# A change to a kernel

A Trainium2 kernel in raw Bass. Each change is traced through the code before it is run; then its result is given, and at the end why.

## The inputs

From the reference program:

~~~python
kernel_name = 'mk_flamingo_gated_d4_seqx_r8_bd17b5'
~~~

The reference program's inputs, by name, type and shape:

~~~text
x: float32 [32, 128, 128]
ctx_1024: float32 [32, 77, 128]
mask_BxSxS2_if1: int32 [32, 128, 77]
g_xattn: float32 [4]
g_ffn: float32 [4]
L0_xattn_W: float32 [128, 256]
L0_xattn_b: float32 [128]
L0_ffn_w_gate: float32 [384, 128]
L0_ffn_w_up: float32 [384, 128]
L0_ffn_w_down: float32 [128, 384]
L1_xattn_in_proj_weight: float32 [384, 128]
L1_xattn_in_proj_bias: float32 [384]
L1_xattn_out_w: float32 [128, 128]
L1_xattn_out_b: float32 [128]
L1_ffn_Wp: float32 [128, 128]
L1_ffn_sim_matrix: float32 [8, 128]
L1_ffn_temperature: float32 []
L1_ffn_W1: float32 [8, 128, 512]
L1_ffn_b1: float32 [8, 512]
L1_ffn_W2: float32 [8, 512, 128]
L1_ffn_b2: float32 [8, 128]
L2_xattn_Wq: float32 [128, 128]
L2_xattn_Wkv: float32 [128, 256]
L2_xattn_Wproj: float32 [128, 128]
L2_xattn_q_gamma: float32 [8]
L2_xattn_k_gamma: float32 [8]
L2_ffn_W1: float32 [128, 512]
L2_ffn_b1: float32 [512]
L2_ffn_quantum_phases: float32 [512]
L2_ffn_quantum_weights_real: float32 [512]
L2_ffn_quantum_weights_imag: float32 [512]
L2_ffn_W2: float32 [512, 128]
L2_ffn_b2: float32 [128]
L3_xattn_Wq: float32 [128, 128]
L3_xattn_Wk: float32 [128, 128]
L3_xattn_Wv: float32 [128, 128]
L3_xattn_Wo: float32 [128, 128]
L3_xattn_bo: float32 [128]
L3_ffn_gate_w: float32 [16, 128]
L3_ffn_Wg: float32 [16, 512, 128]
L3_ffn_Wu: float32 [16, 512, 128]
L3_ffn_Wd: float32 [16, 128, 512]
L3_ffn_Sg: float32 [256, 128]
L3_ffn_Su: float32 [256, 128]
L3_ffn_Sd: float32 [128, 256]
~~~

## The kernel

This version passes the check below. Parts that the changes do not touch are left out, as marked.

~~~python
from contextlib import ExitStack
import concourse.bass as bass
from concourse import mybir
F32 = mybir.dt.float32
BF16 = mybir.dt.bfloat16
I32 = mybir.dt.int32
I16 = mybir.dt.int16
ALU = mybir.AluOpType
ACT = mybir.ActivationFunctionType
X = mybir.AxisListType.X
RMAX = bass.bass_isa.ReduceOp.max
P = 128
D = 128
NT = 32
KEYS = 77
HEADS = 16
HD = D // HEADS
GROUPS = 4
HG = HEADS // GROUPS
NTOK = NT * P
BLK = 512
# ... lines 22 to 34 left out
    def one(self, name):
        self.made.append(self.nc.alloc_semaphore(f"{self.stage}_{name}"))
        return self.made[-1]
# ... lines 38 to 49 left out
class Norm:
    CHUNKS = (4, 4, 8, 8, 8)
    def __init__(self, nc, ctx, t, stage, s, dst, who, bank=0, ring=True, banks=2, chunks=CHUNKS, like=None, ready=False, rows=None):
        self.t, self.dst, self.who, self.bank, self.ring, self.banks = t, dst, who, bank, ring, banks
        self.at = [slice(sum(chunks[:c]), sum(chunks[:c + 1])) for c in range(len(chunks))]
        self.ready = ready
        self.stat, self.var_ready, self.rooted, self.recip, self.scaled = (
            s.one("stat"), s.one("var_ready"), s.one("rooted"), s.one("recip"), s.one("scaled"))
        self.normed = {e: s.one(f"normed_{e}") for e in sorted(set(who))}
        self.turned, self.kept = s.one("turned"), s.one("kept")
        self.rows, self.ranked = rows, s.one("ranked")
# ... lines 61 to 65 left out
        else:
            self.st = ctx.enter_context(nc.sbuf_tensor(stage + "_st", [P, NT, 6], F32))
            self.mv = ctx.enter_context(nc.sbuf_tensor(stage + "_mv", [P, NT, 2], F32))
        self.rstd = ctx.enter_context(nc.sbuf_tensor(stage + "_rstd", [P, NT], F32))
        self.shift = ctx.enter_context(nc.sbuf_tensor(stage + "_shift", [P, NT], F32))
    def chunk_of(self, b):
        return next(c for c, at in enumerate(self.at) if at.stop >= (b + 1) * TB)
# ... lines 73 to 75 left out
        at = self.at[c]
# ... lines 77 to 84 left out
        at = self.at[c]
# ... lines 86 to 89 left out
        at = self.at[c]
# ... lines 91 to 97 left out
    def centre(self, eng, e, b):
# ... lines 99 to 101 left out
        for i in range(TB):
            if self.who[i] == e:
                n = b * TB + i
                xb, rstd, shift = self.t["x"][:, n * P:(n + 1) * P], self.rstd[:, n:n + 1], self.shift[:, n:n + 1]
# ... lines 106 to 110 left out
    def turn(self, pe, b):
        for sem in self.normed.values():
            pe.wait_ge(sem, b + 1)
        if b >= self.banks:
            pe.wait_ge(self.kept, b - self.banks + 1)
        for i in range(TB):
            ins = pe.transpose(self.t["ps"][:, self.bank + b % self.banks, i * P:(i + 1) * P], self.dst(b * TB + i), self.t["ident"][:])
        ins.then_inc(self.turned, 1)
# ... lines 119 to 123 left out
def concat_linear(nc, t, d):
    WB = 32
    NW = 9 * P // WB
    with ExitStack() as ctx:
        s = Sems(nc, ctx, "l0x")
        norm = Norm(nc, ctx, t, "l0x", s, two_blocks(t["stage"]), ("pool", "pool", "pool", "act"))
        loads, summed, mean_ready, mixed, mixed_kept, linear, residual = (
            s.one("loads"), s.one("summed"), s.one("mean_ready"), s.one("mixed"), s.one("mixed_kept"), s.one("linear"), s.one("residual"))
        mix_clear, weights, w_steps = s.one("mix_clear"), s.one("weights"), s.one("w_steps")
# ... lines 133 to 137 left out
        ps, w = t["ps"], t["wstat"]
# ... lines 139 to 159 left out
        def _(v):
# ... lines 161 to 165 left out
            def add(b):
                if b == 0:
                    v.wait_ge(gates, 1)
                v.wait_ge(linear, b + 1)
                xb = t["x"][:, b * BLK:(b + 1) * BLK]
                v.scalar_tensor_tensor(xb, ps[:, 2 + b % 4, :], t["gate"][:, 0:1], xb, ALU.mult, ALU.add).then_inc(residual, 1)
# ... lines 172 to 207 left out
        def _(pool):
# ... lines 209 to 235 left out
            spread = t["to_features"][:].rearrange("p b (h d) -> p b h d", d=HD)
# ... lines 237 to 245 left out
        def _(pe):
            def context():
                pe.wait_ge(loads, 32)
                pe.wait_ge(mean_ready, 1)
                pe.matmul(ps[0:NT, 6, 0:D], ctx_sum[:], w[:, 128:256], start=True, stop=False)
                pe.matmul(ps[0:NT, 6, 0:D], t["ones"][0:1, 0:NT], t["row"][0:1, 0:D], start=False, stop=True).then_inc(mixed, 1)
            def linears(b):
# ... lines 253 to 257 left out
                for i in range(TB):
# ... lines 259 to 261 left out
                    ins = pe.matmul(dst, t["ident"][:, n:n + 1].broadcast_to([P, P]), mix[:], start=False, stop=True)
                ins.then_inc(linear, 1)
            pe.wait_ge(pool_steps, FIRST_CONSTS)
            norm.turn(pe, 0)
            norm.turn(pe, 1)
            context()
            for b in range(NBLK):
                linears(b)
                if b + 2 < NBLK:
                    norm.turn(pe, b + 2)
        @block.scalar
        def _(sc):
            sc.wait_ge(gates_here, 32)
            sc.activation(t["gate"][:], t["graw"][:], ACT.Tanh).then_inc(gates, 1)
# ... lines 276 to 278 left out
            for b in range(NBLK):
# ... lines 280 to 282 left out
                if b == 1:
                    sc.wait_ge(mixed, 1)
                    sc.wait_ge(mix_clear, 1)
                    sc.activation(mix[0:NT, :], ps[0:NT, 6, 0:D], ACT.Copy).then_inc(mixed_kept, 1)
# ... lines 287 to 290 left out
def norm_project(nc, t, d, layer, bias_qk=False, row_any=None):
    CH = 8
    NCH = NT // CH
    with ExitStack() as ctx:
        s = Sems(nc, ctx, layer + "np")
        stat, var_ready, rooted, recip, ranked, scaled, normed = (
            s.one("stat"), s.one("var_ready"), s.one("rooted"), s.one("recip"), s.one("ranked"),
            s.one("scaled"), s.one("normed"))
        turned, kept, q_made, q_kept = s.one("turned"), s.one("kept"), s.one("q_made"), s.one("q_kept")
        ps, w = t["ps"], t["wstat"]
        st = ctx.enter_context(nc.sbuf_tensor(layer + "_np_st", [P, NT, 6], F32))
        mv = ctx.enter_context(nc.sbuf_tensor(layer + "_np_mv", [P, NT, 2], F32))
        rstd = ctx.enter_context(nc.sbuf_tensor(layer + "_np_rstd", [P, NT], F32))
        shift = ctx.enter_context(nc.sbuf_tensor(layer + "_np_shift", [P, NT], F32))
        xn = [ctx.enter_context(nc.sbuf_tensor(f"{layer}_np_xn{p}", [P, BLK], F32)) for p in range(2)]
        block = ctx.enter_context(nc.Block())
        @block.vector
        def _(v):
# ... lines 309 to 314 left out
            def scales(c):
                at = slice(c * CH, (c + 1) * CH)
                v.wait_ge(rooted, c + 1)
                v.reciprocal(rstd[:, at], rstd[:, at]).then_inc(recip, 1)
                v.wait_ge(recip, c + 1)
# ... lines 320 to 322 left out
                v.scalar_tensor_tensor(shift[:, at], mv[:, at, 0], -1.0, rstd[:, at], ALU.mult, ALU.mult).then_inc(scaled, 1)
# ... lines 324 to 329 left out
        def _(pool):
            for b in range(NBLK):
                pool.wait_ge(scaled, b * TB // CH + 1)
                if b >= 2:
                    pool.wait_ge(turned, b - 1)
                for i in range(TB):
                    n = b * TB + i
                    ins = pool.tensor_scalar(xn[b % 2][:, i * P:(i + 1) * P], t["x"][:, n * P:(n + 1) * P], rstd[:, n:n + 1], shift[:, n:n + 1],
                                             ALU.mult, ALU.add)
                ins.then_inc(normed, 1)
        @block.tensor
        def _(pe):
            def turn(b):
                pe.wait_ge(normed, b + 1)
                if b >= 2:
                    pe.wait_ge(kept, b - 1)
                for i in range(TB):
                    ins = pe.transpose(ps[:, b % 2, i * P:(i + 1) * P], xn[b % 2][:, i * P:(i + 1) * P], t["ident"][:])
                ins.then_inc(turned, 1)
# ... lines 349 to 353 left out
            for b in range(NBLK + 1):
                if b < NBLK:
                    turn(b)
                if b >= 1:
                    query(b - 1)
        @block.scalar
        def _(sc):
            bias = lambda i: dict(bias=t["cols"][:, i:i + 1]) if bias_qk else {}
            fn = ACT.Identity if bias_qk else ACT.Copy
            def root(c):
                at = slice(c * CH, (c + 1) * CH)
                sc.wait_ge(var_ready, (c + 1) * CH)
                sc.activation(rstd[:, at], mv[:, at, 1], ACT.Sqrt, bias=t["eps_ln"][:]).then_inc(rooted, 1)
            def turn(b):
                sc.wait_ge(turned, b + 1)
                sc.activation(t["xnT"][:, b * BLK:(b + 1) * BLK], ps[:, b % 2, :], ACT.Copy).then_inc(kept, 1)
            def query(b):
                sc.wait_ge(q_made, b + 1)
                sc.activation(t["xnT"][:, b * BLK:(b + 1) * BLK], ps[:, 2 + b % 2, :], fn, **bias(0)).then_inc(q_kept, 1)
            root(0)
            for b in range(NBLK + 1):
                if b % 2 == 0 and b // 2 + 1 < NCH:
                    root(b // 2 + 1)
                if b < NBLK:
                    turn(b)
# ... lines 379 to 396 stand in the diff
        stat, var_ready, st = s.one("stat"), s.one("var_ready"), ctx.enter_context(nc.sbuf_tensor(layer + "_st", [P, 2, 6], F32))
        ps, w = t["ps"], t["wstat"]
        scale = float(HD) ** -0.5
# ... lines 400 to 413 stand in the diff
            return slice(GK * g + L * c, GK * g + min(L * c + L, GK))
# ... lines 415 to 421 stand in the diff
                for c, row, key, n in FROM:
                    sp.dma_start(vrows[j % 2][row:row + n, c, :], t["vall"][key:key + n, j * MV * P:(j + 1) * MV * P]).then_inc(v_here[j % 2], 16)
        @block.gpsimd
        def _(pool):
            def keys(n):
                if n >= 2:
                    pool.wait_ge(scored, n - 1)
                pool.tensor_tensor(kblk[n % 2][:].rearrange("p (h k) -> p h k", k=KEYS),
                                   t["kT"][:, n * KEYS:(n + 1) * KEYS].unsqueeze(1).broadcast_to([P, HG, KEYS]),
                                   t["groupmask"][:].unsqueeze(2).broadcast_to([P, HG, KEYS]), ALU.mult).then_inc(kblk_ready, 1)
            def values(n):
                if n >= 2:
                    pool.wait_ge(heads_made, n - 1)
                j = n // MV
# ... lines 436 to 451 stand in the diff
            keys(1)
            step = Chain(pool, mask_step)
            step(pool.memset(own_head[:], 1.0))
            step(pool.affine_select(out=own_head[:], in_=own_head[:], compare_op=ALU.is_ge, fill=0.0, base=0,
                                    pattern=[[L, PIECES], [-KEYS, HG]], channel_multiplier=1))
            step(pool.affine_select(out=own_head[:], in_=own_head[:], compare_op=ALU.is_ge, fill=0.0, base=KEYS - 1,
                                    pattern=[[-L, PIECES], [KEYS, HG]], channel_multiplier=-1))
# ... lines 459 to 480 stand in the diff
                pe.wait_ge(kblk_ready, n + 1)
                if n >= 1:
                    pe.wait_ge(shifted, n)
                if masked:
                    for g in range(GROUPS):
                        pe.matmul(ps[:, 2 + g, 0:GK].rearrange("p (h k) -> p h k", k=KEYS), t["identb"][:],
                                  t["maskall"][:, n * KEYS:(n + 1) * KEYS].unsqueeze(1).broadcast_to([P, HG, KEYS]), start=True, stop=False)
                for g in range(GROUPS):
                    rows = slice(32 * g, 32 * g + 32)
# ... lines 490 to 576 stand in the diff
                v.wait_ge(scored, n + 1)
                v.tensor_reduce(rowmax[n % 2][:].rearrange("p (b h) -> p b h", h=HG), scores, X, ALU.max).then_inc(maxed, 1)
# ... lines 579 to 594 stand in the diff
                v.wait_ge(residual, n + 1)
                if n >= 2:
                    v.wait_ge(var_ready, n - 1)
                v.bn_stats(st[:, n % 2, :], t["x"][:, n * P:(n + 1) * P]).then_inc(stat, 1)
# ... lines 599 to 627 stand in the diff
    C = 3
    W = C * BLK
    EARLY = 2
    BY_ACT = 3
    QMAX = 32767.0
    with ExitStack() as ctx:
        s = Sems(nc, ctx, "l0f")
        norm = Norm(nc, ctx, t, "l0f", s, two_blocks(t["stage"]), ("pool", "pool", "pool", "act"))
        steps, own_max, all_max, w_turned, w_kept, x_ready, scales = (
            s.one(n) for n in ("steps", "own_max", "all_max", "w_turned", "w_kept", "x_ready", "scales"))
        gate_made, gate_kept, up_made, up_kept, gate_q, sig_made, sig_whole = (
            s.one(n) for n in ("gate_made", "gate_kept", "up_made", "up_kept", "gate_q", "sig_made", "sig_whole"))
        h_made, h_q, h_q_act, up_q, o_made, found, o_raised, o_ready, down_made, residual, magic_ready, reduced = (
            s.one(n) for n in ("h_made", "h_q", "h_q_act", "up_q", "o_made", "found", "o_raised", "o_ready", "down_made", "residual", "magic_ready", "reduced"))
        after = Norm(nc, ctx, t, "l0f_after", Sems(nc, ctx, "l0f_after"), two_blocks(t["stage"]), ("pool", "pool", "pool", "act"), bank=4, chunks=(TB,) * NBLK, like=norm)
        q_made, q_kept = s.one("q_made"), s.one("q_kept")
        ps, wraw, wT = t["ps"], t["l0f_wraw"], t["l0f_wT"]
        def sb(name, shape, dt=F32):
            return ctx.enter_context(nc.sbuf_tensor("l0f_" + name, shape, dt))
        up, gate = t["l0f_up"], sb("gate", [P, NBLK * W])
        kT, vall, w_later = up[:, 0:NT * KEYS], up[0:KEYS, NT * KEYS:NT * KEYS + NT * P], t["wstat"]
        loads, kl_made, kl_kept, vl_made, vl_kept = s.one("loads"), s.one("kl_made"), s.one("kl_kept"), s.one("vl_made"), s.one("vl_kept")
        FIRST = 2 * NTOK // W
        qg_more, qu_more = (sb(f"{n}_more", [P, (NBLK - FIRST) * W], I16) for n in ("qg", "qu"))
# ... lines 652 to 661 left out
        def whole(j):
            return at(gate[:].bitcast(I32), j)
        def col(k, i):
            return qs[:, 6 * k + i:6 * k + i + 1]
        XS, GATE, H, UP, O = range(5)
        @block.sync
        def _(sp):
            sp.dma_start(w_later[:, 0:512], d[f"{later}_W"]).then_inc(loads, 16)
            sp.dma_start(t["cols"][:, 0:3], d[f"{later}_bqkv"]).then_inc(loads, 16)
        @block.vector
        def _(v):
            step = Chain(v, steps)
            def maximum(k, j, a):
                v.tensor_reduce(maxes[:, k * NBLK + j:k * NBLK + j + 1], a, X, ALU.max, apply_absolute_value=True).then_inc(reduced, 1)
            def overall(k, so_far):
                v.wait_ge(reduced, so_far)
                v.tensor_reduce(col(k, 0), maxes[:, k * NBLK:(k + 1) * NBLK], X, ALU.max).then_inc(own_max, 1)
            def highest(k, n):
                v.wait_ge(all_max, n)
                v.tensor_reduce(col(k, 1), ps[:, 6, 0:P], X, ALU.max).then_inc(found, 1)
# ... lines 682 to 691 left out
            def quantise_x(b):
                xb = t["xnT"][:, b * BLK:(b + 1) * BLK]
                step(v.tensor_scalar(xb, xb, col(XS, 3), MAGIC, ALU.mult, ALU.add))
                v.tensor_scalar(xb, xb, MAGIC, col(XS, 2), ALU.subtract, ALU.mult).then_inc(x_ready, 1)
            def gate_max(j):
                v.wait_ge(gate_kept, j + 1)
                maximum(GATE, j, at(gate, j))
# ... lines 699 to 701 left out
            def quantise_gate(j):
                v.tensor_scalar(qg(j), at(gate, j), col(GATE, 3), None, ALU.mult).then_inc(gate_q, 1)
            def times_sigmoid(j):
                v.wait_ge(sig_whole, j + 1)
                v.scalar_tensor_tensor(at(gate, j), whole(j), 65535.0, qg(j), ALU.min, ALU.mult).then_inc(h_made, 1)
            def h_max(j):
                v.wait_ge(h_made, j + 1)
                maximum(H, j, at(gate, j))
            def quantise_h(j):
                v.tensor_scalar(qg(j), at(gate, j), col(H, 3), None, ALU.mult).then_inc(h_q, 1)
            def times_up(j):
# ... lines 713 to 717 left out
                v.tensor_tensor(at(gate, j), qg(j), qu(j), ALU.mult).then_inc(o_made, 1)
            def o_max(j):
                v.wait_ge(o_made, j + 1)
                maximum(O, j, at(gate, j))
            def raise_o(b):
                v.tensor_scalar(at(gate, b), at(gate, b), col(O, 3), MAGIC, ALU.mult, ALU.add).then_inc(o_raised, 1)
            def add(b):
                v.wait_ge(down_made, b + 1)
                xb = t["x"][:, b * BLK:(b + 1) * BLK]
                v.scalar_tensor_tensor(xb, ps[:, b % 4, :], col(O, 5), xb, ALU.mult, ALU.add).then_inc(residual, 1)
# ... lines 728 to 747 left out
            step(v.tensor_scalar(col(H, 4), col(GATE, 2), 1.0 / 65536.0, None, ALU.mult))
            step(v.tensor_scalar(col(H, 5), col(H, 4), 1.0 / QMAX, None, ALU.mult))
# ... lines 750 to 777 left out
            step(v.tensor_scalar(col(O, 5), col(O, 2), t["gate"][:, gate_at:gate_at + 1], None, ALU.mult))
# ... lines 779 to 794 left out
        def _(sc):
            def keep_gate(j):
                sc.wait_ge(gate_made, j + 1)
                sc.activation(at(gate, j), ps[:, 3 * (j % 2):3 * (j % 2) + 3, :], ACT.Copy).then_inc(gate_kept, 1)
            def keep_up(j):
                sc.wait_ge(up_made, j + 1)
                sc.activation(at(up, j), ps[:, 3 * (j % 2):3 * (j % 2) + 3, :], ACT.Copy).then_inc(up_kept, 1)
# ... lines 802 to 941 left out
def route_scores(nc, t, d, stage, E, norm):
    with ExitStack() as ctx:
        s = Sems(nc, ctx, stage + "r")
        rows = t["own_rows"]
        ln = Norm(nc, ctx, t, stage + "r", s, lambda n: rows[:, n, 0:D], ("pool", "pool", "pool", "dve" if norm else "act"), ring=False, ready=True)
        loads, steps, sq_ready, norm_ready, vec_ready, vec_turned, vec_kept, both_made, both_kept = (
# ... lines 948 to 950 left out
        ps, w = t["ps"], t["wstat"]
# ... lines 952 to 1086 left out
def top_two(nc, t, E, gate_at):
    with ExitStack() as ctx:
        s = Sems(nc, ctx, "top2")
        steps, rank_ready, shifted, exp_ready = s.one("steps"), s.one("rank_ready"), s.one("shifted"), s.one("exp_ready")
        def sb(name, shape):
            return ctx.enter_context(nc.sbuf_tensor("top2_" + name, shape, F32))
        rank, work, best = (sb(n, [P, NT, E]) for n in ("rank", "work", "best"))
        one, two = t["hots"]
        v1, v2, first, p1, p2 = (sb(n, [P, NT]) for n in ("v1", "v2", "first", "p1", "p2"))
        sc_ = t["scores"][:, :, 0:E]
        wide = lambda a: a[:].unsqueeze(2).broadcast_to([P, NT, E])
# ... lines 1098 to 1118 left out
            step(v.tensor_scalar(p1[:], p1[:], t["gate"][:, gate_at:gate_at + 1], None, ALU.mult))
# ... lines 1120 to 1126 left out
def token_layer(nc, u, d, E, K, gate_at, out):
# ... lines 1128 to 1136 left out
    W, R, AHEAD = 3, 4, 4
# ... lines 1138 to 1140 left out
    with ExitStack() as ctx:
        s = Sems(nc, ctx, "topk")
        steps, shifted, exp_ready, probs_ready, seg_turned, counted, summed, spread_ready, spread = (
# ... lines 1144 to 1150 left out
        loads, gate_made, up_made, gelu_ready, up_kept, h_ready, down_made, out_kept, added, x_stored, rows_stored = (
# ... lines 1152 to 1157 left out
        def sb(name, shape, dt=F32):
            return ctx.enter_context(nc.sbuf_tensor("topk_" + name, shape, dt))
        def sbs(name, shape, n, dt=F32):
            return [sb(f"{name}{p}", shape, dt) for p in range(n)]
        score, reset, rows = sb("score", [P, E, NT]), u["reset"], u["own_rows"]
        top, total = sb("top", [P, NT]), sb("total", [P, NT])
# ... lines 1164 to 1170 left out
        tri, ones = sb("tri", [P, P], BF16), sb("ones", [P, P], BF16)
# ... lines 1172 to 1187 left out
        ps, ident = u["ps"], u["ident"]
        gate = u["gate"][:, gate_at:gate_at + 1]
# ... lines 1190 to 1199 left out
        weights = rows[:, :, D:D + E].rearrange("p n e -> p e n")
        mask_e = u["to_heads"][:, P - HEADS:P]
        block = ctx.enter_context(nc.Block())
        cols = lambda b: slice(b * BLK, (b + 1) * BLK)
        wide = dict(channel_multiplier=0, allow_small_or_imprecise_dtypes=True)
# ... lines 1205 to 1231 left out
            step(pool.tensor_copy(ones[:], u["ones"][:]))
# ... lines 1233 to 1242 left out
            def add(b):
                pool.wait_ge(out_kept, b + 1)
                pool.tensor_tensor(u["x"][:, cols(b)], u["x"][:, cols(b)], shared[b % 2][:], ALU.add).then_inc(added, 1)
# ... lines 1246 to 1282 left out
        def _(sc):
# ... lines 1284 to 1295 left out
            def keep_out(b):
                sc.wait_ge(down_made, b + 1)
                if b >= 2:
                    sc.wait_ge(added, b - 1)
                sc.activation(shared[b % 2][:], ps[:, 2 + b % 2, :], ACT.Copy, scale=gate).then_inc(out_kept, 1)
# ... lines 1301 to 1460 left out
        def _(v):
# ... lines 1462 to 1549 left out
            def weigh(g):
                v.wait_ge(x_down, g + 1)
                if g >= 2:
                    v.wait_ge(y_added, 16 * TB * (g - 1))
                v.scalar_tensor_tensor(y[g % 2], ps[:, 4 + g % 2, :].rearrange("p (i d) -> p i d", d=D), gate,
                                       xg[g % R][:, :, D + g:D + g + 1].broadcast_to([P, TB, D]), ALU.mult, ALU.mult).then_inc(y_ready, 1)
# ... lines 1556 to 1590 left out
def slot_lists(nc, u, stage, E, NG, two_choices):
    G = u["G"]
    GS = G * P
    RW = D if two_choices else D + E
# ... lines 1595 to 1597 left out
    with ExitStack() as ctx:
# ... lines 1599 to 1604 left out
        def sb(name, shape, dt=F32):
            return ctx.enter_context(nc.sbuf_tensor(f"{stage}_slots_{name}", shape, dt))
        rows, zero = u["own_rows"], sb("zero", [P, RW])
# ... lines 1608 to 1623 left out
        ps = u["ps"]
        sel = u["sel"]
        flat = lambda a: a[:].rearrange("p e n -> p (e n)")
        W = E * NT
        block = ctx.enter_context(nc.Block())
        wide = dict(channel_multiplier=0, allow_small_or_imprecise_dtypes=True)
# ... lines 1630 to 1647 left out
            sp.dma_start(by_tile(u["rows"][NTOK:NTOK + BLK, :]), zero[:].unsqueeze(1).broadcast_to([P, TB, RW])).then_inc(stored, 16)
            sp.dma_start(by_tile(u["rows"][0:NTOK, :]), rows[:]).then_inc(stored, 16)
# ... lines 1650 to 1727 left out
def chosen_experts(nc, u, d, stage, E, NG, C):
    G = u["G"]
    GS = G * P
    W = 3
# ... lines 1732 to 1735 left out
    with ExitStack() as ctx:
# ... lines 1737 to 1741 left out
        ps = u["ps"]
        def sbs(name, shape, n):
            return [ctx.enter_context(nc.sbuf_tensor(f"{stage}_g_{name}{p}", shape, F32)) for p in range(n)]
# ... lines 1745 to 1792 left out
        def _(pe):
            def turn(g):
                pe.wait_ge(x_came[g % W], 16 * G * (g // W + 1))
                if g >= 2:
                    pe.wait_ge(x_kept, g - 1)
                for i in range(G):
                    ins = pe.transpose(ps[:, 6 + g % 2, i * P:(i + 1) * P], xg[g % W][:, i, :], u["ident"][:])
                ins.then_inc(x_turned, 1)
# ... lines 1801 to 1867 left out
def combine_project(nc, t, d, layer, later):
    KB = 352
    NK = NT * KEYS // KB
    R = 8
    with ExitStack() as ctx:
        s = Sems(nc, ctx, layer + "c")
        loads, halved, added, stat, var_ready, rooted, recip, scaled, normed, turned, kept = (
# ... lines 1875 to 1885 left out
        ps, w = t["ps"], t["wstat"]
        def sbs(name, shape, n):
            return [ctx.enter_context(nc.sbuf_tensor(f"{layer}_c_{name}{p}", shape, F32)) for p in range(n)]
        yg, xn, qsq, qn = sbs("yg", [P, 2, D], R), sbs("xn", [P, BLK], 2), sbs("qsq", [P, BLK], 2), sbs("qn", [P, BLK], 2)
        st, mv, rstd, shift = sbs("st", [P, NT, 6], 1)[0], sbs("mv", [P, NT, 2], 1)[0], sbs("rstd", [P, NT], 1)[0], sbs("shift", [P, NT], 1)[0]
# ... lines 1891 to 1896 left out
        at = lambda b: slice(b * TB, (b + 1) * TB)
        cols = lambda n: slice(n * P, (n + 1) * P)
# ... lines 1899 to 1915 left out
        def _(pe):
# ... lines 1917 to 1931 left out
            def values(b):
                if b >= 1:
                    pe.wait_ge(v_kept, b)
                for i, n in enumerate(tiles(b)):
                    ins = pe.matmul(ps[0:KEYS, 5, i * P:(i + 1) * P], t["ctxT"][:, n * KEYS:(n + 1) * KEYS], w[:, 256:384], start=True, stop=True)
                ins.then_inc(v_made, 1)
            def turn(b):
                pe.wait_ge(normed, b + 1)
                if b >= 2:
                    pe.wait_ge(kept, b - 1)
                for i in range(TB):
                    ins = pe.transpose(ps[:, b % 2, i * P:(i + 1) * P], xn[b % 2][:, i * P:(i + 1) * P], t["ident"][:])
                ins.then_inc(turned, 1)
# ... lines 1945 to 1991 left out
        def _(sc):
# ... lines 1993 to 1999 left out
            def values(b):
                sc.wait_ge(v_made, b + 1)
                sc.activation(t["vall"][:, b * BLK:(b + 1) * BLK], ps[0:KEYS, 5, :], ACT.Copy).then_inc(v_kept, 1)
# ... lines 2003 to 2056 left out
            def add(b):
                for n in tiles(b):
                    v.wait_ge(came[n % R], 32 * (n // R + 1))
                    v.scalar_tensor_tensor(t["x"][:, cols(n)], yg[n % R][:, 0, :], t["share"][:, n:n + 1], t["x"][:, cols(n)],
                                           ALU.mult, ALU.add).then_inc(halved, 1)
                for n in tiles(b):
                    v.wait_ge(halved, n + 1)
                    v.scalar_tensor_tensor(t["x"][:, cols(n)], yg[n % R][:, 1, :], t["share"][:, NT + n:NT + n + 1], t["x"][:, cols(n)],
                                           ALU.mult, ALU.add).then_inc(added, 1)
# ... lines 2066 to 2105 left out
def sine_ffn(nc, t, d, stage, gate_at, w_later):
# ... lines 2107 to 2110 left out
    UP = 5
    with ExitStack() as ctx:
        s = Sems(nc, ctx, stage)
        norm = Norm(nc, ctx, t, stage, s, two_blocks(t["stage"]), ("pool", "pool", "pool", "pool"), bank=5, banks=1, ready=True)
        after = Norm(nc, ctx, t, stage + "_after", Sems(nc, ctx, stage + "_after"), lambda n: t["xc"][:, n * P:(n + 1) * P], ("pool", "pool", "act", "dve"),
                     ring=False, chunks=(5 * TB, TB, TB, TB), rows=t["row_any"])
        q_made, q_kept = s.one("q_made"), s.one("q_kept")
        loads, steps, phase_ready, angles, sines, amp_ready = (
# ... lines 2119 to 2121 left out
        down_made, residual, gb_ready, biased = s.one("down_made"), s.one("residual"), s.one("gb_ready"), s.one("biased")
        ps = t["ps"]
        def sbs(name, shape, n):
            return [ctx.enter_context(nc.sbuf_tensor(f"{stage}_sb_{name}{p}", shape, F32)) for p in range(n)]
        w = sbs("w", [P, 2 * C * P + C], 1)[0]
        h, ga, sn = sbs("h", [P, C, BLK], 3), sbs("ga", [P, BLK], RING), sbs("sn", [P, BLK], C)
        b2, gb = sbs("b2", [P, D], 1)[0], sbs("gb", [P, D], 1)[0]
# ... lines 2129 to 2225 left out
        def _(pool):
            def bias(b):
                xb = t["x"][:, b * BLK:(b + 1) * BLK].rearrange("p (n d) -> p n d", d=D)
                pool.wait_ge(norm.normed["pool"], b + 1)
                pool.tensor_tensor(xb, xb, gb[:].unsqueeze(1).broadcast_to([P, TB, D]), ALU.add).then_inc(biased, 1)
# ... lines 2231 to 2237 left out
            pool.tensor_scalar(gb[:], b2[:], t["gate"][:, gate_at:gate_at + 1], None, ALU.mult).then_inc(gb_ready, 1)
# ... lines 2239 to 2250 left out
        def _(v):
# ... lines 2252 to 2287 left out
            def add(b):
                v.wait_ge(down_made, b + 1)
                v.wait_ge(biased, b + 1)
                xb = t["x"][:, b * BLK:(b + 1) * BLK]
                v.scalar_tensor_tensor(xb, ps[:, 6 + b % 2, :], t["gate"][:, gate_at:gate_at + 1], xb, ALU.mult, ALU.add).then_inc(residual, 1)
                v.wait_ge(residual, b + 1)
                after.tiles(v, b * TB, (b + 1) * TB)
# ... lines 2295 to 2333 left out
def build(nc, d, out, stages=range(8)):
    with ExitStack() as ctx:
# ... lines 2336 to 2345 left out
        sb("gate", [P, 8])
        sb("ident", [P, P])
        sb("identb", [P, P], BF16)
        sb("ones", [P, P])
# ... lines 2350 to 2366 left out
        sb("cols", [P, 16])
# ... lines 2368 to 2370 left out
        t["ps"] = ctx.enter_context(nc.psum_tensor("ps", [P, 8, 512], F32))
        def keys_and_values(own, layer):
            return (own.enter_context(nc.sbuf_tensor(layer + "_kT", [P, NT * KEYS], F32)),
                    own.enter_context(nc.sbuf_tensor(layer + "_vall", [KEYS, NT * P], F32)))
# ... lines 2375 to 2380 left out
        def token_choice():
            with ExitStack() as own:
# ... lines 2383 to 2388 left out
                u["rows"] = nc.dram_tensor("l3f_rows", (NTOK, D + E), F32).ap()
                route_scores(nc, u, d, "l3f", E, False)
                token_layer(nc, u, d, E, BLK, 7, out)
        def routed(stage, E, NG, G, select, norm, experts, two_choices=False):
            with ExitStack() as own:
# ... lines 2394 to 2401 left out
                u["rows"] = nc.dram_tensor(stage + "_rows", (NTOK + BLK, RW), F32).ap()
# ... lines 2403 to 2444 left out
def laid_out(i):
# ... lines 2446 to 2462 left out
    def rows(w):
# ... lines 2464 to 2468 left out
    up, gate, down = a["L0_ffn_w_up"], a["L0_ffn_w_gate"], a["L0_ffn_w_down"]
# ... lines 2470 to 2477 left out
    turn = lambda w: w.transpose(0, 2, 1)
# ... lines 2479 to 2491 left out
~~~

## The check

Each version is built for the chip and then run in the instruction-level simulator with its race detector on. The run must end, and the outputs must be finite and agree with the reference within bounds. A version can fail by a data race, a semaphore race, a deadlock, NaN or inf, wrong values, a read of memory that it has not written, or a refusal by the build. The simulator fills memory that was never written with NaN and refuses most reads of bytes that still belong to an earlier tile.

## Change 1, to the kernel above

~~~diff
--- before.py
+++ after.py
@@ -379,18 +379,20 @@
                 if b >= 1:
                     query(b - 1)
 def attention(nc, t, d, layer, gate_at, bias_v=False, bias_out=False, masked=False):
-    AHEAD = 4
+    AHEAD = 2
     GK = HG * KEYS
     PIECES, L = 3, 103
     FROM = [(0, 0, 0, 77), (0, 77, 0, 26), (1, 0, 26, 51), (1, 51, 0, 52), (2, 0, 52, 25), (2, 25, 0, 77), (2, 102, 0, 1)]
     MV = 4
+    H = KEYS // 2 + 1
+    TURN = (0, 1, 6)
     with ExitStack() as ctx:
         s = Sems(nc, ctx, layer)
         loads, mask_step, v_here = s.one("loads"), s.one("mask_step"), s.two("v_here")
-        kblk_ready, scored, maxed, shifted, exped, summed, recip, normed = (
-            s.one("kblk_ready"), s.one("scored"), s.one("maxed"), s.one("shifted"), s.one("exped"), s.one("summed"),
-            s.one("recip"), s.one("normed"))
-        out_kept = s.one("out_kept")
+        kblk_ready, scored, maxed, shifted, exped, summed, recip = (
+            s.one("kblk_ready"), s.one("scored"), s.one("maxed"), s.one("shifted"), s.one("exped"), s.one("summed"), s.one("recip"))
+        folded, widened, share_turned, both_kept, row_made, row_ready, out_kept = (
+            s.one("folded"), s.one("widened"), s.one("share_turned"), s.one("both_kept"), s.one("row_made"), s.one("row_ready"), s.one("out_kept"))
         turned, turned_kept, vpad_ready, heads_made, heads_kept, out_made, residual = (
             s.one("turned"), s.one("turned_kept"), s.one("vpad_ready"), s.one("heads_made"), s.one("heads_kept"),
             s.one("out_made"), s.one("residual"))
@@ -400,14 +402,13 @@
         def sbs(name, shape, n):
             return [ctx.enter_context(nc.sbuf_tensor(f"{layer}_{name}{p}", shape, F32)) for p in range(n)]
         kblk, prob = sbs("kblk", [P, GK], 2), sbs("prob", [P, HEADS, KEYS], 4)
-        pt, oT = sbs("pt", [L, PIECES, GROUPS, P], 2), sbs("oT", [P, P], 2)
+        pt, oT, both = sbs("pt", [L, PIECES, GROUPS, P], 2), sbs("oT", [P, P], 2), sbs("both", [P, 2 * P], 2)
         rden, rowmax, rowsum = sbs("rden", [P, HEADS], 2), sbs("rowmax", [P, HEADS], 2), sbs("rowsum", [P, HEADS], 2)
-        vrows, vpad, gated = sbs("vrows", [L, PIECES, MV * P], 2), sbs("vpad", [L, PIECES, P], 2), sbs("gated", [P, D], 2)
+        vrows, vpad = sbs("vrows", [L, PIECES, MV * P], 2), sbs("vpad", [L, PIECES, P], 2)
         own_head, vmask = sbs("own_head", [L, PIECES, HG], 1)[0], sbs("vmask", [L, PIECES, P], 1)[0]
-        product_bias = bias_out and not masked
-        BP = P if masked else 1
-        bo, gb, gb_ready, biased = sbs("bo", [P, D], 1)[0], sbs("gb", [P, D], 1)[0], s.one("gb_ready"), s.one("biased")
-        OT, OUT = ps[:, 0, 0:P], ps[:, 1, 0:D]
+        half, gated, wide = sbs("half", [P, HEADS, H], 2), sbs("gated", [P, D], 2), sbs("wide", [P, HEADS, HD], 2)
+        bo = sbs("bo", [1, D], 1)[0]
+        OT_SHARE, SHARE, OUT, ROW = ps[:, 7, 0:2 * P], ps[:, 7, P:2 * P], ps[:, 7, 2 * P:3 * P], ps[0:1, 7, 3 * P:4 * P]
         block = ctx.enter_context(nc.Block())
         scores = ps[:, 2:6, 0:GK].rearrange("p b (h k) -> p b h k", k=KEYS)
         def piece(g, c):
@@ -415,7 +416,7 @@
         @block.sync
         def _(sp):
             if bias_out:
-                sp.dma_start(bo[0:BP, :], d[f"{layer}_bo"].partition_broadcast(BP)).then_inc(loads, 16)
+                sp.dma_start(bo[:], d[f"{layer}_bo"].partition_broadcast(1)).then_inc(loads, 16)
             for j in range(NT // MV):
                 if j >= 2:
                     sp.wait_ge(vpad_ready, MV * (j - 1))
@@ -436,16 +437,19 @@
                 if n % MV == 0:
                     pool.wait_ge(v_here[j % 2], 16 * len(FROM) * (j // 2 + 1))
                 pool.tensor_tensor(vpad[n % 2][:], vrows[j % 2][:, :, (n % MV) * P:(n % MV + 1) * P], vmask[:], ALU.mult).then_inc(vpad_ready, 1)
-            def divide(n):
-                pool.wait_ge(recip, n + 1)
-                pool.tensor_tensor(prob[n % 4][:], prob[n % 4][:], rden[n % 2][:].unsqueeze(2).broadcast_to([P, HEADS, KEYS]), ALU.mult).then_inc(normed, 1)
-            def bias(n):
-                xb = t["x"][:, n * P:(n + 1) * P]
-                pool.tensor_tensor(xb, xb, gb[:], ALU.add).then_inc(biased, 1)
+            def fold(n):
+                pool.wait_ge(exped, n + 1)
+                if n >= 2:
+                    pool.wait_ge(summed, n - 1)
+                pool.tensor_tensor(half[n % 2][:, :, 0:H - 1], prob[n % 4][:, :, 0:H - 1], prob[n % 4][:, :, H - 1:KEYS - 1], ALU.add).then_inc(folded, 1)
+                pool.tensor_copy(half[n % 2][:, :, H - 1:H], prob[n % 4][:, :, KEYS - 1:KEYS]).then_inc(folded, 1)
+            def heads(n):
+                pool.wait_ge(both_kept, n + 1)
+                if n >= 2:
+                    pool.wait_ge(out_made, n - 1)
+                pool.tensor_tensor(oT[n % 2][:], both[n % 2][:, 0:P], both[n % 2][:, P:2 * P], ALU.mult).then_inc(heads_kept, 1)
             def add(n):
                 pool.wait_ge(out_kept, n + 1)
-                if masked:
-                    pool.wait_ge(biased, n + 1)
                 xb = t["x"][:, n * P:(n + 1) * P]
                 pool.tensor_tensor(xb, xb, gated[n % 2][:], ALU.add).then_inc(residual, 1)
             keys(0)
@@ -459,22 +463,18 @@
             for c in range(PIECES):
                 step(pool.tensor_copy(vmask[:, c, :].rearrange("k (g i c) -> k g i c", g=GROUPS, i=HG),
                                       own_head[:, c, :].unsqueeze(1).unsqueeze(3).broadcast_to([L, GROUPS, HG, HD])))
-            if masked:
-                pool.wait_ge(loads, 16)
-                pool.tensor_scalar(gb[:], bo[:], t["gate"][:, gate_at:gate_at + 1], None, ALU.mult).then_inc(gb_ready, 1)
-                pool.wait_ge(gb_ready, 1)
-            for it in range(1 - AHEAD, NT):
-                if it + AHEAD + 1 < NT:
-                    keys(it + AHEAD + 1)
-                if 0 <= it + 1 < NT:
-                    values(it + 1)
-                if it >= 1:
-                    add(it - 1)
-                if masked and it >= 0:
-                    bias(it)
-                if 0 <= it + AHEAD - 2 < NT:
-                    divide(it + AHEAD - 2)
-            add(NT - 1)
+            keys(2)
+            for k in range(NT + 2):
+                if k + 3 < NT:
+                    keys(k + 3)
+                if k >= 2:
+                    add(k - 2)
+                if k < NT:
+                    fold(k)
+                if 1 <= k <= NT:
+                    heads(k - 1)
+                if k < NT:
+                    values(k)
         @block.tensor
         def _(pe):
             def score(n):
@@ -490,87 +490,95 @@
                     ins = pe.matmul(ps[:, 2 + g, 0:GK], t["xnT"][rows, n * P:(n + 1) * P], kblk[n % 2][rows, :], start=not masked, stop=True,
                                     tile_position=(32 * g, 0))
                 ins.then_inc(scored, 1)
-            def turn(n, c):
-                if c == 0:
-                    pe.wait_ge(normed, n + 1)
-                k = PIECES * n + c
-                if k >= 2:
-                    pe.wait_ge(turned_kept, k - 1)
+            def turn(n):
+                pe.wait_ge(exped, n + 1)
                 weights = prob[n % 4][:].rearrange("p h k -> p (h k)")
-                for g in range(GROUPS):
-                    at = piece(g, c)
-                    ins = pe.transpose(ps[0:at.stop - at.start, 6 + k % 2, g * P:g * P + P], weights[:, at], t["ident"][:])
-                ins.then_inc(turned, 1)
-            def weigh(n, c):
-                if c == 0:
-                    pe.wait_ge(vpad_ready, n + 1)
+                for c in range(PIECES):
                     if n >= 1:
-                        pe.wait_ge(heads_kept, n)
-                pe.wait_ge(turned_kept, PIECES * n + c + 1)
-                rows = min(L, GK - L * c)
-                for g in range(GROUPS):
-                    ins = pe.matmul(ps[32 * g:32 * g + 32, 0, 0:P], vpad[n % 2][0:rows, c, 32 * g:32 * g + 32], pt[n % 2][0:rows, c, g, :],
-                                    start=(c == 0), stop=(c == PIECES - 1), tile_position=(0, 32 * g))
-                if c == PIECES - 1:
-                    ins.then_inc(heads_made, 1)
+                        pe.wait_ge(turned_kept, PIECES * (n - 1) + c + 1)
+                    for g in range(GROUPS):
+                        at = piece(g, c)
+                        ins = pe.transpose(ps[0:at.stop - at.start, TURN[c], g * P:g * P + P], weights[:, at], t["ident"][:])
+                    ins.then_inc(turned, 1)
+            def turn_share(n):
+                pe.wait_ge(widened, n + 1)
+                pe.transpose(SHARE, wide[n % 2][:].rearrange("p h d -> p (h d)"), t["ident"][:]).then_inc(share_turned, 1)
+            def weigh(n):
+                pe.wait_ge(vpad_ready, n + 1)
+                if n >= 1:
+                    pe.wait_ge(both_kept, n)
+                if n >= 2:
+                    pe.wait_ge(out_kept, n - 1)
+                if n == 0 and bias_out:
+                    pe.wait_ge(row_ready, 1)
+                for c in range(PIECES):
+                    pe.wait_ge(turned_kept, PIECES * n + c + 1)
+                    rows = min(L, GK - L * c)
+                    for g in range(GROUPS):
+                        ins = pe.matmul(ps[32 * g:32 * g + 32, 7, 0:P], vpad[n % 2][0:rows, c, 32 * g:32 * g + 32], pt[n % 2][0:rows, c, g, :],
+                                        start=(c == 0), stop=(c == PIECES - 1), tile_position=(0, 32 * g))
+                ins.then_inc(heads_made, 1)
             def output(n):
                 pe.wait_ge(heads_kept, n + 1)
                 if n >= 1:
                     pe.wait_ge(out_kept, n)
-                if product_bias:
-                    pe.matmul(OUT, t["ones"][0:1, :], bo[0:1, :], start=True, stop=False)
-                pe.matmul(OUT, oT[n % 2][:], w[:, 384:512], start=not product_bias, stop=True).then_inc(out_made, 1)
+                if bias_out:
+                    pe.matmul(OUT, t["ones"][0:1, :], bo[:], start=True, stop=False)
+                pe.matmul(OUT, oT[n % 2][:], w[:, 384:512], start=not bias_out, stop=True).then_inc(out_made, 1)
+            if bias_v:
+                pe.matmul(ROW, t["cols"][:, 2:3], w[:, 384:512], start=True, stop=True).then_inc(row_made, 1)
             for n in range(AHEAD):
                 score(n)
-            if product_bias:
-                pe.wait_ge(loads, 16)
-            for n in range(NT):
-                turn(n, 0)
-                turn(n, 1)
-                if n >= 1:
-                    output(n - 1)
-                weigh(n, 0)
-                turn(n, 2)
-                weigh(n, 1)
-                if n + AHEAD < NT:
-                    score(n + AHEAD)
-                weigh(n, 2)
-            output(NT - 1)
+            for k in range(NT + 2):
+                if 1 <= k <= NT:
+                    weigh(k - 1)
+                if k >= 2:
+                    output(k - 2)
+                if 1 <= k <= NT:
+                    turn_share(k - 1)
+                if k < NT:
+                    turn(k)
+                if k + AHEAD < NT:
+                    score(k + AHEAD)
         @block.scalar
         def _(sc):
             def exponent(n):
                 sc.wait_ge(shifted, n + 1)
                 sc.activation(prob[n % 4][:], prob[n % 4][:], ACT.Exp, scale=scale).then_inc(exped, 1)
+            def keep_turned(n):
+                if n >= 2:
+                    sc.wait_ge(heads_made, n - 1)
+                for c in range(PIECES):
+                    rows = min(L, GK - L * c)
+                    sc.wait_ge(turned, PIECES * n + c + 1)
+                    sc.activation(pt[n % 2][0:rows, c, :, :].rearrange("k g q -> k (g q)"), ps[0:rows, TURN[c], :], ACT.Copy).then_inc(turned_kept, 1)
+            def widen(n):
+                sc.wait_ge(recip, n + 1)
+                if n >= 2:
+                    sc.wait_ge(share_turned, n - 1)
+                sc.activation(wide[n % 2][:], rden[n % 2][:].unsqueeze(2).broadcast_to([P, HEADS, HD]), ACT.Copy).then_inc(widened, 1)
+            def keep_heads(n):
+                sc.wait_ge(heads_made, n + 1)
+                sc.wait_ge(share_turned, n + 1)
+                if n >= 2:
+                    sc.wait_ge(heads_kept, n - 1)
+                sc.activation(both[n % 2][:], OT_SHARE, ACT.Copy).then_inc(both_kept, 1)
             def keep_out(n):
                 sc.wait_ge(out_made, n + 1)
                 if n >= 2:
                     sc.wait_ge(residual, n - 1)
                 sc.activation(gated[n % 2][:], OUT, ACT.Copy, scale=t["gate"][:, gate_at:gate_at + 1]).then_inc(out_kept, 1)
-            def keep_turned(n):
-                if n >= 2:
-                    sc.wait_ge(heads_made, n - 1)
-                for c in range(PIECES):
-                    if c == 2 and n >= 1:
-                        keep_out(n - 1)
-                    k, rows = PIECES * n + c, min(L, GK - L * c)
-                    sc.wait_ge(turned, k + 1)
-                    sc.activation(pt[n % 2][0:rows, c, :, :].rearrange("k g q -> k (g q)"), ps[0:rows, 6 + k % 2, :], ACT.Copy).then_inc(turned_kept, 1)
-            def keep_heads(n):
-                sc.wait_ge(heads_made, n + 1)
-                if n >= 2:
-                    sc.wait_ge(out_made, n - 1)
-                if bias_v:
-                    sc.activation(oT[n % 2][:], OT, ACT.Identity, bias=t["cols"][:, 2:3]).then_inc(heads_kept, 1)
-                else:
-                    sc.activation(oT[n % 2][:], OT, ACT.Copy).then_inc(heads_kept, 1)
-            for n in range(AHEAD - 1):
-                exponent(n)
-            for n in range(NT):
-                keep_turned(n)
-                if n + AHEAD - 1 < NT:
-                    exponent(n + AHEAD - 1)
-                keep_heads(n)
-            keep_out(NT - 1)
+            exponent(0)
+            for k in range(NT + 2):
+                if 1 <= k <= NT:
+                    widen(k - 1)
+                    keep_heads(k - 1)
+                if k >= 2:
+                    keep_out(k - 2)
+                if k < NT:
+                    keep_turned(k)
+                if k + 1 < NT:
+                    exponent(k + 1)
         @block.vector
         def _(v):
             def largest(n):
@@ -579,16 +587,17 @@
             def shift(n):
                 if n >= 4:
                     v.wait_ge(turned, PIECES * (n - 3))
+                    v.wait_ge(folded, 2 * (n - 3))
                 v.wait_ge(maxed, n + 1)
                 v.tensor_tensor(prob[n % 4][:].rearrange("p (b h) k -> p b h k", h=HG), scores,
                                 rowmax[n % 2][:].rearrange("p (b h) -> p b h", h=HG).unsqueeze(3).broadcast_to([P, GROUPS, HG, KEYS]),
                                 ALU.subtract).then_inc(shifted, 1)
             def total(n):
-                v.wait_ge(exped, n + 1)
-                v.tensor_reduce(rowsum[n % 2][:], prob[n % 4][:], X, ALU.add).then_inc(summed, 1)
+                v.wait_ge(folded, 2 * (n + 1))
+                v.tensor_reduce(rowsum[n % 2][:], half[n % 2][:], X, ALU.add).then_inc(summed, 1)
             def invert(n):
                 if n >= 2:
-                    v.wait_ge(normed, n - 1)
+                    v.wait_ge(widened, n - 1)
                 v.wait_ge(summed, n + 1)
                 v.reciprocal(rden[n % 2][:], rowsum[n % 2][:]).then_inc(recip, 1)
             def spread(n):
@@ -599,29 +608,27 @@
             def joined(n):
                 v.wait_ge(stat, n + 1)
                 v.bn_aggr(t["mv"][:, n, :], st[:, n % 2, :]).then_inc(var_ready, 1)
-            for n in range(AHEAD - 1):
-                largest(n)
-                shift(n)
-                if n >= 1:
-                    total(n - 1)
-                    invert(n - 1)
-            for n in range(NT):
-                ahead, behind = n + AHEAD - 1, n - 2
-                if ahead < NT:
-                    largest(ahead)
-                if behind >= 0:
-                    spread(behind)
-                if ahead < NT:
-                    shift(ahead)
-                if ahead - 1 < NT:
-                    total(ahead - 1)
-                if behind >= 0:
-                    joined(behind)
-                if ahead - 1 < NT:
-                    invert(ahead - 1)
-            for n in range(NT - 2, NT):
-                spread(n)
-                joined(n)
+            largest(0)
+            shift(0)
+            if bias_out:
+                v.wait_ge(loads, 16)
+                if bias_v:
+                    v.wait_ge(row_made, 1)
+                    v.tensor_tensor(bo[:], bo[:], ROW, ALU.add).then_inc(row_ready, 1)
+                else:
+                    v.tensor_copy(bo[:], bo[:]).then_inc(row_ready, 1)
+            for k in range(NT + 2):
+                if k + 1 < NT:
+                    largest(k + 1)
+                    shift(k + 1)
+                if k >= 2:
+                    spread(k - 2)
+                if k < NT:
+                    total(k)
+                if k >= 2:
+                    joined(k - 2)
+                if k < NT:
+                    invert(k)
 def quantised_ffn(nc, t, d, gate_at, later):
     KB = 352
     NK = NT * KEYS // KB
~~~

### Trace

1. Hunks in order.
- Constants: `AHEAD` 4→2, `H = 39`, `TURN = (0, 1, 6)`; semaphores `normed`, `gb_ready`, `biased` go; `folded`, `widened`, `share_turned`, `both_kept`, `row_made`, `row_ready` come.
- Buffers: `both`, `half`, `wide` new, `bo` becomes [1,D], `gb` gone. Bank 7 now holds OT (0:128), SHARE (128:256), OUT (256:384), ROW (partition 0, 384:512).
- SP: `bo` is loaded on one partition.
- Pool: `divide` and `bias` replaced by `fold` and `heads`; new loop over k.
- PE: whole-tile `turn`, `weigh`, new `turn_share`, bias row matmul, new loop.
- ACT: `widen`, wide `keep_heads`, new loop.
- DVE: `total` reads `half`, `invert` waits `widened`, `bo` is fixed up, new loop.

2. Arithmetic of the fold. `half[:, :, 0:38] = prob[0:38] + prob[38:76]`, and `half[38:39] = prob[76:77]`. That covers 77 keys once each, so the 39-wide sum equals the old `rowsum`. Two increments per tile; `total(n)` waits `folded` 2(n+1), which both instructions must reach.

3. Is dividing after the value product the same? `wide[q, h, d] = rden[q, h]` is transposed to SHARE[(h d), q]. `vmask` is laid out "k (g i c)", so OT's row is (4g+i)*8+c, and prob's head is "(b h)" = 4g+i. The rows match, and OT*SHARE is the normalised head output in the transposed layout that `output` needs. The value bias: normalised weights sum to one, so bv passes through as bv·Wo. `pe.matmul(ROW, t["cols"][:, 2:3], w[:, 384:512])` gives [1,128] = bv·Wo, and `bo + ROW` enters OUT through the ones row before the gate scale. For a masked layer, gate*(out+bo) equals the old separate `gb` addition. The values agree up to rounding.

4. Legality. `v.tensor_tensor(bo[:], bo[:], ROW, ALU.add)` has one PSUM input on partition 0, output in SBUF. Pool's `heads` touches `both` and `oT` only, both SBUF. Turned pieces are 103, 103 and 308-206 = 102 rows; `keep_turned` reads exactly `rows`. PSUM writes stay fp32, and each one stays within a bank.

5. Bank 7 is the crowded place: can PE write it while ACT reads it? PE at k issues weigh(k-1), output(k-2), turn_share(k-1). ACT at k issues keep_heads(k-1), keep_out(k-2).
- k=1: weigh(0) waits `row_ready` when there is an output bias, so DVE's ROW read is over. turn_share(0) follows. keep_heads(0) waits `heads_made` 1 and `share_turned` 1.
- k=2: weigh(1) waits `both_kept` 1. output(0) waits `heads_kept` 1. turn_share(1) comes last. keep_heads(1) waits `share_turned` 2. By the Trainium skill's TensorE page, matmuls complete in program order, so output(0) is complete too. keep_out(0) then reads with no PE write in flight.
- k=17: weigh(16) waits `both_kept` 16, which is keep_heads(15), and `out_kept` 15, which is keep_out(14). Those are the only ACT reads of iteration 16, so both reads are over before the first write.
- k=33: output(31) waits `heads_kept` 32, and `out_kept` 31. keep_out(31) waits `out_made` 32.
These waits keep reader and writer apart at every trip.

6. Written bits in bank 7. Each weigh group opens with start at c=0 per quadrant and finishes c=2 before any other matmul in the bank. OUT's two matmuls are adjacent. The transpose follows. The Trainium skill's PSUM page says a start clears bits and not data, so OT survives output's start and the transpose. No group is open across another's start.

7. Banks 0, 1, 6. turn(n), piece c waits `turned_kept` 3(n-1)+c+1, the copy of the same bank for n-1. keep_turned waits `turned` 3n+c+1. Only PE and ACT use these banks. Scores stay in 2..5: score(n) waits `shifted` n, after DVE's read.

8. Slot reuse.
- `prob`, 4 slots: shift(4) waits `turned` 3 (turn(0)) and `folded` 2 (fold(0)); `total` no longer reads it, and exponent(0) precedes turn(0).
- `half`: fold(2) waits `summed` 1, total(0).
- `rden`: invert(2) waits `widened` 1, its sole reader.
- `wide`: widen(2) waits `share_turned` 1.
- `both`: keep_heads(2) waits `heads_kept` 1. `oT`: heads(2) waits `out_made` 1.
- `pt`: keep_turned(2) waits `heads_made` 1. `gated`: keep_out(2) waits `residual` 1. `vpad`: values(2) waits `heads_made` 1.
- `rowsum`: total(2) overwrites what invert(0) read. total(2) waits `folded` 6; fold(2) comes after heads(0) on Pool, which waited `both_kept` 1, behind widen(0) and `recip` 1. Ordered.
- `kblk`: keys(2) waits `scored` 1, score(0).
- `bo`: DVE waits `loads` 16, writes, then `row_ready`; PE waits it in weigh(0), before output(0).

9. Does the removed `biased` wait leave an unordered access to x? `bias` has gone with it. x is read and written by Pool's add(n), then read by DVE's spread(n) after `residual` n+1. Nothing remains unordered.

10. Deadlock, startup. PE: ROW, score(0), score(1) waiting `shifted` 1 and `kblk_ready` 2. Pool gives keys 0, 1 and then keys(2) after `scored` 1. DVE does shift(0), waits `loads` and `row_made` (issued first on PE), then largest(1), shift(1). ACT exponent(0) waits `shifted` 1. PE turn(0) gets `exped` 1; score(2) gets `kblk_ready` 3 and `shifted` 2.

11. Deadlock, middle k. PE's weigh and output need iteration k-1 of the others. turn_share(k-1) needs widen(k-1), first on ACT(k), which needs invert(k-1) of DVE(k-1). score(k+2) needs keys(k+2) from Pool(k-1) and shift(k+1), at the head of DVE(k), needing `scored` k+2 from PE(k-1). ACT keep_heads and keep_out need PE(k) up to turn_share. Pool add(k-2) needs keep_out; fold(k) needs exponent(k) of ACT(k-1); heads(k-1) needs keep_heads(k-1). DVE spread(k-2) needs add(k-2), and total(k) needs fold(k). All arrows point one way. In the tail k=32, 33, the counts end at 32 heads, 32 outs, 32 residuals; spread(31) at k=33 gets `residual` 32. No cycle.

12. Space. Added: `both` 2048, `half` 2*16*39*4 = 4992, `wide` 1024; less `gb` 512. Growth is 7552 bytes per partition. Neither the persistent set nor the total is fully printed, so no total can be formed. Semaphores grow by three.

13. Names: nothing printed still uses `normed`, `gb`, `OT`, `product_bias` or `BP`. `t["cols"][:, 2:3]` was read under `bias_v` before, and w's 384:512 also. A call with `bias_v` but no `bias_out` would drop the bias, but the calls are left out.

14. Weighing: no fault follows from the printed lines. The riskiest access is keep_heads and keep_out reading bank 7 beside PE's three kinds of write. It is closed by `pe.wait_ge(both_kept, n)` with `pe.wait_ge(out_kept, n - 1)` in `weigh`, and `sc.wait_ge(share_turned, n + 1)`. Residual doubt is the unseen space total and flags of the calls. The forecast is a pass.

Verdict before the run: it passes the check (chance of passing: 85 in 100).

### Result

The version passed the check. It also gave the right result on a Trainium2 chip.

## Why change 1 passed

A near version failed with a data race:

~~~text
PsumBankConflict: PSUM bank conflict (core 0): Activation READ(ps) and the earlier PE WRITE(ps) both use PSUM bank 7, partitions 0-31, and nothing orders them: the earlier instruction is PE instruction #432 and engine Activation is only synchronized with PE instructions through #423.
Prior Instruction I-2390 :  PE Matmult wait:S[l1x_turned_kept]>=6 out=[dt.float32@ps_set+3584:[[4096, 32], [1, 128]]] in=[dt.float32@l1x_pt1_set+1024:[[1536, 102], [1, 128]], dt.float32@l1x_vpad1_set+256:[[384, 102], [1, 32]]] start_tensor_calc=False stop_tensor_calc=True tile_size=(128, 32) tile_position=(0, 0) 
[cut]
~~~

From that version to this one:

~~~diff
--- before.py
+++ after.py
@@ -503,6 +503,4 @@
             def turn_share(n):
                 pe.wait_ge(widened, n + 1)
-                if n >= 1:
-                    pe.wait_ge(both_kept, n)
                 pe.transpose(SHARE, wide[n % 2][:].rearrange("p h d -> p (h d)"), t["ident"][:]).then_inc(share_turned, 1)
             def weigh(n):
@@ -510,4 +508,8 @@
                 if n >= 1:
                     pe.wait_ge(both_kept, n)
+                if n >= 2:
+                    pe.wait_ge(out_kept, n - 1)
+                if n == 0 and bias_out:
+                    pe.wait_ge(row_ready, 1)
                 for c in range(PIECES):
                     pe.wait_ge(turned_kept, PIECES * n + c + 1)
@@ -522,6 +524,4 @@
                     pe.wait_ge(out_kept, n)
                 if bias_out:
-                    if n == 0:
-                        pe.wait_ge(row_ready, 1)
                     pe.matmul(OUT, t["ones"][0:1, :], bo[:], start=True, stop=False)
                 pe.matmul(OUT, oT[n % 2][:], w[:, 384:512], start=not bias_out, stop=True).then_inc(out_made, 1)
@@ -531,8 +531,9 @@
                 score(n)
             for k in range(NT + 2):
+                if 1 <= k <= NT:
+                    weigh(k - 1)
                 if k >= 2:
                     output(k - 2)
                 if 1 <= k <= NT:
-                    weigh(k - 1)
                     turn_share(k - 1)
                 if k < NT:
@@ -572,8 +573,7 @@
                 if 1 <= k <= NT:
                     widen(k - 1)
+                    keep_heads(k - 1)
                 if k >= 2:
                     keep_out(k - 2)
-                if 1 <= k <= NT:
-                    keep_heads(k - 1)
                 if k < NT:
                     keep_turned(k)
~~~

The easiest place to break was PSUM bank 7. The change puts `OT_SHARE`, `OUT` and `ROW` there; before it, `OT` had bank 0 and `OUT` bank 1. The deciding rule is on the skill's PSUM page and in the message: two engines may not use one bank and quadrant unordered, even at disjoint columns.

The near version issued `output(k - 2)`, `weigh(k - 1)`, `turn_share(k - 1)` on PE, and `keep_out(k - 2)` before `keep_heads(k - 1)` on Activation. The message's PE matmul waits `l1x_turned_kept` >= 6 and reads `pt1`: it is piece 2 of `weigh(1)`, group 0. The Activation read is not named; likely it is `keep_out(0)`. That read needed only `out_made` 1, and `weigh(1)` did not wait for `out_kept`.

Now `weigh(n)` waits `both_kept` n and `out_kept` n-1, so both earlier Activation reads are over before PE writes. PE then issues output and `turn_share`. `keep_heads(k - 1)` waits `share_turned` k, the last PE write of the trip, and `keep_out(k - 2)` follows it on the Activation queue. At k=33 `output(31)` waits `heads_kept` 32 and `out_kept` 31. `row_ready`, now waited in `weigh(0)`, puts DVE's read of `ROW` before the first group.

The trace in hindsight. Step 5 decided it.

Step 6 is false in "No group is open across another's start": for each c the loop runs g = 0 to 3, so group 0 is open when groups 1, 2 and 3 start, and they are also other matmuls in the bank. They are safe because each writes its own quadrant and, by the PSUM page, a start clears only the quadrants written.

Step 13's "nothing printed still uses `normed`, `gb`" is too wide: `norm_project` and `sine_ffn` print their own; it holds inside `attention`.

The recounted 7552 bytes and three extra semaphores stand. Steps 12 and 13 rested on left-out lines, the space total and the call flags; the pass settles both for this build.

To carry over. When a change moves several PSUM regions into one bank, check every engine's reads and writes against all other engines' reads and writes of that bank and quadrant, whatever the columns, and trace which wait closes each trip's last read before the next write.
